# First unit's layer-norm statistics, inverse deviation, shift and normalisation split into two half-unit chains across Vector, GpSimd and Scalar

A Trainium2 kernel in raw Bass, reviewed for correctness before it was run.

## The reference

~~~python
import numpy as np
import jax
import jax.numpy as jnp
def _softmax(x, axis=-1):
    return jax.nn.softmax(x, axis=axis)
def _gelu(x):
    return jax.nn.gelu(x, approximate=True)
def _silu(x):
    return jax.nn.silu(x)
def _sigmoid(x):
    return jax.nn.sigmoid(x)
def _layernorm(x, axis=-1, eps=1e-05):
    m = jnp.mean(x, axis=axis, keepdims=True)
    v = jnp.var(x, axis=axis, keepdims=True)
    return (x - m) / jnp.sqrt(v + eps)
def _scatter_add(tgt, idx, src, axis=0):
    return tgt.at[idx].add(src)
def _segment_sum(src, seg, n):
    return jax.ops.segment_sum(src, seg, n)
kernel_name = 'mk_prb_d1_jaxref_r8_5249ec'
def setup_inputs(seed: int=0):
    np.random.seed(seed)
    _w = jnp.asarray
    def _L0_attn_setup():
        import jax, jax.numpy as jnp
        import numpy as np
        N_EMBD = 128
        BLOCK_SIZE = 256
        ATTN_SPAN = 32
        LN_EPS = 1e-05
        def _band_mask(T, span, dtype):
            ones = jnp.ones((T, T), dtype=dtype)
            return jnp.tril(ones, 0) * (1.0 - jnp.tril(ones, -span))
        def _layer_norm(h, w, b):
            mu = jnp.mean(h, axis=-1, keepdims=True)
            var = jnp.var(h, axis=-1, keepdims=True)
            return (h - mu) * jax.lax.rsqrt(var + LN_EPS) * w + b
        key = jax.random.key(seed)
        k_x, k_w, k_b, k_lw = jax.random.split(key, 4)
        B, T, C = (4, BLOCK_SIZE, N_EMBD)
        x = jax.random.normal(k_x, (B, T, C), dtype=jnp.float32)
        lim = 1.0 / np.sqrt(C)
        W_qkv = jax.random.uniform(k_w, (C, 3 * C), minval=-lim, maxval=lim, dtype=jnp.float32)
        b_qkv = jax.random.uniform(k_b, (3 * C,), minval=-lim, maxval=lim, dtype=jnp.float32)
        ln_w = jnp.ones((C,), dtype=jnp.float32)
        ln_b = jnp.zeros((C,), dtype=jnp.float32)
        return {'x': x, 'W_qkv': W_qkv, 'b_qkv': b_qkv, 'ln_w': ln_w, 'ln_b': ln_b}
    _L0_attn_in = _L0_attn_setup()
    def _L0_ffn_setup():
        import jax, jax.numpy as jnp
        import numpy as np
        INT4_QMAX = 7.0
        def simulate_quantize_int4(w):
            scale = jnp.max(jnp.abs(w)) / INT4_QMAX
            q = jnp.clip(jnp.round(w / scale), -8.0, 7.0)
            return q * scale
        key = jax.random.key(seed)
        k_x, k_w, k_bias, k_a, k_b = jax.random.split(key, 5)
        d_in, features, rank = (128, 128, 16)
        x = jax.random.normal(k_x, (4, 1024, d_in), dtype=jnp.float32)
        kernel = jax.random.normal(k_w, (d_in, features), dtype=jnp.float32)
        bias = jax.random.normal(k_bias, (features,), dtype=jnp.float32)
        a = jax.random.normal(k_a, (d_in, rank), dtype=jnp.float32) * (1.0 / np.sqrt(d_in))
        b = jax.random.normal(k_b, (rank, features), dtype=jnp.float32) * 0.01
        return {'x': x, 'kernel': kernel, 'bias': bias, 'a': a, 'b': b}
    _L0_ffn_in = _L0_ffn_setup()
    _d = {'L0_attn_x': _L0_attn_in['x'], 'L0_attn_W_qkv': _L0_attn_in['W_qkv'], 'L0_attn_b_qkv': _L0_attn_in['b_qkv'], 'L0_attn_ln_w': _L0_attn_in['ln_w'], 'L0_attn_ln_b': _L0_attn_in['ln_b'], 'L0_ffn_kernel': _L0_ffn_in['kernel'], 'L0_ffn_bias': _L0_ffn_in['bias'], 'L0_ffn_a': _L0_ffn_in['a'], 'L0_ffn_b': _L0_ffn_in['b']}
    _x0 = _d['L0_attn_x']
    _d['L0_attn_x'] = jax.random.normal(jax.random.fold_in(jax.random.key(seed), 1), (4, 1024, 128), dtype=_x0.dtype)
    del _x0
    return _d
def reference(L0_attn_x, L0_attn_W_qkv, L0_attn_b_qkv, L0_attn_ln_w, L0_attn_ln_b, L0_ffn_kernel, L0_ffn_bias, L0_ffn_a, L0_ffn_b):
    def _L0_attn_ref(x, W_qkv, b_qkv, ln_w, ln_b):
        import jax, jax.numpy as jnp
        import numpy as np
        N_EMBD = 128
        BLOCK_SIZE = 256
        ATTN_SPAN = 32
        LN_EPS = 1e-05
        def _band_mask(T, span, dtype):
            ones = jnp.ones((T, T), dtype=dtype)
            return jnp.tril(ones, 0) * (1.0 - jnp.tril(ones, -span))
        def _layer_norm(h, w, b):
            mu = jnp.mean(h, axis=-1, keepdims=True)
            var = jnp.var(h, axis=-1, keepdims=True)
            return (h - mu) * jax.lax.rsqrt(var + LN_EPS) * w + b
        B, T, C = x.shape
        qkv = x @ W_qkv + b_qkv
        q, k, v = jnp.split(qkv, 3, axis=-1)
        scale = np.sqrt(C * ATTN_SPAN).astype(np.float32)
        scores = jnp.einsum('bid,bjd->bij', q, k) / scale
        scores = scores * _band_mask(T, ATTN_SPAN, x.dtype)[None, :, :]
        out = jnp.einsum('bij,bjd->bid', scores, v)
        return _layer_norm(out, ln_w, ln_b)
    def _L0_ffn_ref(x, kernel, bias, a, b):
        import jax, jax.numpy as jnp
        import numpy as np
        INT4_QMAX = 7.0
        def simulate_quantize_int4(w):
            scale = jnp.max(jnp.abs(w)) / INT4_QMAX
            q = jnp.clip(jnp.round(w / scale), -8.0, 7.0)
            return q * scale
        w = simulate_quantize_int4(kernel)
        y = jnp.einsum('bsd,df->bsf', x, w) + bias
        lora = jnp.einsum('bsr,rf->bsf', jnp.einsum('bsd,dr->bsr', x, a), b)
        return y + lora
    x = L0_attn_x
    xn = _layernorm(x, axis=-1)
    x = x + _L0_attn_ref(xn, L0_attn_W_qkv, L0_attn_b_qkv, L0_attn_ln_w, L0_attn_ln_b) + _L0_ffn_ref(xn, L0_ffn_kernel, L0_ffn_bias, L0_ffn_a, L0_ffn_b)
    return x
_drawn_inputs = setup_inputs
def setup_inputs(seed=0):
    import zlib
    import numpy as np
    out = dict(_drawn_inputs(seed))
    spreads = {'L0_attn_ln_w': (1.0, 0.6), 'L0_attn_ln_b': (0.0, 0.8)}
    factors = {'L0_attn_b_qkv': 4.042, 'L0_ffn_a': 8.0, 'L0_ffn_b': 8.0}
    for name, (base, spread) in spreads.items():
        noise = np.random.default_rng([zlib.crc32(name.encode()), seed]).standard_normal(out[name].shape)
        drawn = base * np.exp(spread * noise) if base else spread * noise
        out[name] = jnp.asarray(drawn.astype(out[name].dtype))
    for name, factor in factors.items():
        out[name] = (out[name] * factor).astype(out[name].dtype)
    return out
~~~

## The kernel before

This version passed the check below.

~~~python
import concourse.bass as bass
from concourse import mybir
from contextlib import ExitStack
F32 = mybir.dt.float32
I32 = mybir.dt.int32
ALU = mybir.AluOpType
ACT = mybir.ActivationFunctionType
AX = mybir.AxisListType
def band_block_kernel(nc, x, w_qkv, b_qkv, ln_w, ln_b, w_ffn, bias_ffn, lora_a, lora_b, out):
    C = 128
    B, T, _ = x.shape
    TILES = 4
    UTOK = TILES * C
    HALFU = TILES // 2
    HTOK = HALFU * C
    HEAD = 2
    UNITS = T // UTOK
    SPAN = 32
    REACH = C + SPAN
    GROUPS = C // SPAN
    RANK = lora_a.shape[1]
    EPS = 1e-5
    SCORE_SCALE = 1.0 / float(C * SPAN) ** 0.5
    QMAX = 7.0
    ROUND = 12582912.0
    TOP12 = -4096
    EARLY = 1
    WARM = (9, 2, 0)
    assert UNITS == 2 and x.shape[2] == C
    x_v = x.rearrange("b (u k p) c -> b u p k c", u=UNITS, p=C)
    out_v = out.rearrange("b (u k p) c -> b u p k c", u=UNITS, p=C)
    with ExitStack() as ctx:
        def sb(name, shape, dt=F32):
            return ctx.enter_context(nc.sbuf_tensor(name, shape, dt))
        def pb(name, shape=(128, 512)):
            return ctx.enter_context(nc.psum_tensor(name, list(shape), F32))
        def sem(name):
            return ctx.enter_context(nc.semaphore(name))
        wqkv_sb = sb("wqkv_sb", [C, 3 * C])
        bqkv_rows = sb("bqkv_rows", [3, C])
        bias_share = sb("bias_share", [C, 3])
        bias_rows = sb("bias_rows", [2, C])
        wf_raw = sb("wf_raw", [C, C])
        a_sb = sb("a_sb", [C, RANK])
        b_sb = sb("b_sb", [RANK, C])
        lnw_b = sb("lnw_b", [C, C])
        ident = sb("ident", [C, C])
        centre = sb("centre", [C, C])
        ones = sb("ones", [C, C])
        inv_rows = sb("inv_rows", [2, C])
        mask = sb("mask", [C, REACH])
        minus_half = sb("minus_half", [C, TILES])
        eps_col = sb("eps_col", [C, TILES])
        qkvT = sb("qkvT", [C, 3 * C])
        warm_out = sb("warm_out", [C, 1])
        g_sb = sb("g_sb", [C, C])
        wv_sb = sb("wv_sb", [C, C])
        aT_sb = sb("aT_sb", [RANK, C])
        wf_sb = sb("wf_sb", [C, C])
        small = sb("small", [C, 12])
        amax, gmax, q0, e7a, e7, scale, rscale, nrscale, sc_hi, sc_lo = (small[:, n:n + 1] for n in range(10))
        dmax = sb("dmax", [C, C])
        quo = sb("quo", [C, C])
        quo_hi = sb("quo_hi", [C, C])
        quo_lo = sb("quo_lo", [C, C])
        res = sb("res", [C, 4, C])
        quo2 = sb("quo2", [C, C])
        qint = sb("qint", [C, C])
        qclip = sb("qclip", [C, C])
        wq4 = sb("wq4", [C, C])
        x_sb = sb("x_sb", [C, B * UNITS * TILES, C])
        stats = [sb(f"stats{h}", [C, TILES, 6]) for h in range(2)]
        meanvar = [sb(f"meanvar{h}", [C, TILES, 2]) for h in range(2)]
        vareps = [sb(f"vareps{h}", [C, TILES]) for h in range(2)]
        rstd = [sb(f"rstd{h}", [C, TILES]) for h in range(2)]
        mr = [sb(f"mr{h}", [C, TILES]) for h in range(2)]
        shift = [sb(f"shift{h}", [C, TILES]) for h in range(2)]
        xt = [sb(f"xt{h}", [C, TILES, C]) for h in range(2)]
        xt_carry = sb("xt_carry", [C, C])
        xtT = [sb(f"xtT{h}", [C, UTOK]) for h in range(2)]
        zT = [sb(f"zT{h}", [C, UTOK]) for h in range(2)]
        sm = [sb(f"sm{h}", [C, TILES, REACH]) for h in range(2)]
        sxT = [sb(f"sxT{h}", [C, UTOK]) for h in range(2)]
        sq_junk = sb("sq_junk", [C, TILES, C])
        ssq = [sb(f"ssq{h}", [C, TILES]) for h in range(2)]
        vareps2 = [sb(f"vareps2{h}", [C, TILES]) for h in range(2)]
        rstd2 = [sb(f"rstd2{h}", [C, TILES]) for h in range(2)]
        att = [sb(f"att{h}", [C, TILES, C]) for h in range(2)]
        xy = [sb(f"xy{h}", [C, TILES, C]) for h in range(2)]
        res_out = [sb(f"res_out{h}", [C, TILES, C]) for h in range(2)]
        w_ps = pb("w_ps")
        xT_ps = pb("xT_ps")
        z_ps = pb("z_ps")
        s_ps = [pb(f"s_ps{n}") for n in range(2)]
        sx_ps = pb("sx_ps")
        o_ps = [pb("o_ps"), w_ps]
        y_ps = pb("y_ps")
        qkvT_ps = (w_ps, xT_ps, y_ps)
        last_sx = (sx_ps, z_ps)
        last_o = (w_ps, xT_ps)
        last_y = (y_ps, s_ps[0])
        wqkv_in, bqkv_in, biasf_in, lnb_in, wf_in, a_in, b_in, lnw_in = (
            sem(n) for n in ("wqkv_in", "bqkv_in", "biasf_in", "lnb_in", "wf_in", "a_in", "b_in", "lnw_in"))
        x_first_in = sem("x_first_in")
        x_in = [sem(f"x_in{h}") for h in range(2)]
        stored = [sem(f"stored{h}") for h in range(2)]
        ones_set = sem("ones_set")
        ident_set = sem("ident_set")
        centre_set = sem("centre_set")
        mask_set = sem("mask_set")
        pool_chain = sem("pool_chain")
        s_ps_zeroed = sem("s_ps_zeroed")
        bias_done = sem("bias_done")
        bias_share_chain = sem("bias_share_chain")
        qkvT_done = sem("qkvT_done")
        qkvT_ready = sem("qkvT_ready")
        aT_done = sem("aT_done")
        aT_ready = sem("aT_ready")
        g_done = sem("g_done")
        g_ready = sem("g_ready")
        wv_done = sem("wv_done")
        wv_ready = sem("wv_ready")
        dmax_ready = sem("dmax_ready")
        gmax_done = sem("gmax_done")
        dve_chain = sem("dve_chain")
        wq4_ready = sem("wq4_ready")
        wf_done = sem("wf_done")
        wf_ready = sem("wf_ready")
        bn_done = sem("bn_done")
        stats_ready = sem("stats_ready")
        vareps_chain = sem("vareps_chain")
        rstd_ready = sem("rstd_ready")
        shift_chain = sem("shift_chain")
        shift_ready = sem("shift_ready")
        xt_head_ready = sem("xt_head_ready")
        xt_tail_ready = sem("xt_tail_ready")
        carry_ready = sem("carry_ready")
        xT_done = sem("xT_done")
        xtT_ready = sem("xtT_ready")
        z_done = sem("z_done")
        zT_ready = sem("zT_ready")
        s_done = sem("s_done")
        sm_ready = sem("sm_ready")
        sx_done = sem("sx_done")
        sxT_ready = sem("sxT_ready")
        o_done = sem("o_done")
        ssq_ready = sem("ssq_ready")
        rstd2_chain = sem("rstd2_chain")
        rstd2_ready = sem("rstd2_ready")
        att_ready = sem("att_ready")
        y_done = sem("y_done")
        xy_ready = sem("xy_ready")
        res_ready = [sem(f"res_ready{h}") for h in range(2)]
        half_sx_done = sem("half_sx_done")
        half_sxT_ready = sem("half_sxT_ready")
        half_o_done = sem("half_o_done")
        half_y_done = sem("half_y_done")
        half_ssq_ready = sem("half_ssq_ready")
        weighted = sem("weighted")
        def unit_of_x(i, h, k, count=1):
            first = (2 * i + h) * TILES + k
            if isinstance(first, int):
                return x_sb[:, first:first + count, :]
            return x_sb[:, bass.ds(first, count), :]
        block = ctx.enter_context(nc.Block())
        @block.sync
        def _(sp):
            sp.dma_start(x_sb[:, HALFU:TILES, :], x_v[0, 0, :, HALFU:TILES, :]).then_inc(x_in[0], 16)
            sp.dma_start(x_sb[:, TILES:2 * TILES, :], x_v[0, 1]).then_inc(x_in[1], 16)
            sp.dma_start(wf_raw[:, :], w_ffn).then_inc(wf_in, 16)
            for h in range(UNITS):
                sp.sem_inc(stored[h], 16)
            sp.wait_ge(x_in[0], 16)
            sp.dma_start(x_sb[:, 2 * TILES:3 * TILES, :], x_v[1, 0]).then_inc(x_in[0], 16)
            sp.dma_start(a_sb[:, :], lora_a).then_inc(a_in, 16)
            sp.dma_start(b_sb[:, :], lora_b).then_inc(b_in, 16)
            sp.dma_start(bias_rows[0:1, :], bias_ffn.rearrange("(a n) -> a n", a=1)).then_inc(biasf_in, 16)
            sp.dma_start(bias_rows[1:2, :], ln_b.rearrange("(a n) -> a n", a=1)).then_inc(lnb_in, 16)
            sp.wait_ge(x_in[1], 16)
            sp.dma_start(x_sb[:, 3 * TILES:4 * TILES, :], x_v[1, 1]).then_inc(x_in[1], 16)
            sp.dma_start(lnw_b[:, :], ln_w.rearrange("(a n) -> a n", a=1).to_broadcast([C, C])).then_inc(lnw_in, 16)
            with sp.Fori(2, B) as i:
                for h in range(UNITS):
                    sp.wait_ge(x_in[h], 16 * i)
                    sp.dma_start(x_sb[:, bass.ds((2 * i + h) * TILES, TILES), :], x_v[i, h]).then_inc(x_in[h], 16)
            with sp.Fori(0, B - 1) as i:
                for h in range(UNITS):
                    sp.wait_ge(res_ready[h], i + 1)
                    sp.dma_start(out_v[i, h], res_out[h][:, :, :]).then_inc(stored[h], 16)
            sp.wait_ge(res_ready[0], B)
            sp.dma_start(out_v[B - 1, 0], res_out[0][:, :, :]).then_inc(stored[0], 16)
            for n in range(2):
                half = slice(n * HALFU, (n + 1) * HALFU)
                sp.wait_ge(res_ready[1], B + n)
                sp.dma_start(out_v[B - 1, 1, :, half, :], res_out[1][:, half, :]).then_inc(stored[1], 16)
            sp.wait_ge(stored[0], 16 * (B + 1))
            sp.wait_ge(stored[1], 16 * (B + 2))
        @block.gpsimd
        def _(pool):
            nc.gpsimd.memset(ones[:, :], 1.0).then_inc(ones_set, 1)
            nc.gpsimd.memset(centre[:, :], -1.0 / C)
            nc.gpsimd.memset(inv_rows[:, :], 1.0 / C)
            nc.gpsimd.memset(ident[:, :], 0.0)
            nc.gpsimd.memset(minus_half[:, :], -0.5)
            nc.gpsimd.memset(eps_col[:, :], EPS)
            nc.gpsimd.memset(mask[:, :], 1.0).then_inc(pool_chain, 1)
            pool.wait_ge(pool_chain, 1)
            nc.gpsimd.affine_select(out=centre[:, :], in_=centre[:, :], compare_op=ALU.not_equal,
                                    fill=1.0 - 1.0 / C, base=0, pattern=[[-1, C]],
                                    channel_multiplier=1).then_inc(centre_set, 1)
            nc.gpsimd.affine_select(out=ident[:, :], in_=ident[:, :], compare_op=ALU.not_equal, fill=1.0,
                                    base=0, pattern=[[-1, C]], channel_multiplier=1).then_inc(ident_set, 1)
            nc.gpsimd.affine_select(out=mask[:, :], in_=mask[:, :], compare_op=ALU.is_ge, fill=0.0,
                                    base=0, pattern=[[1, REACH]], channel_multiplier=-1).then_inc(pool_chain, 1)
            pool.wait_ge(pool_chain, 2)
            nc.gpsimd.affine_select(out=mask[:, :], in_=mask[:, :], compare_op=ALU.is_ge, fill=0.0,
                                    base=SPAN - 1, pattern=[[-1, REACH]],
                                    channel_multiplier=1).then_inc(mask_set, 1)
            def inverse_deviation(i, h):
                u = 2 * i + h
                pool.wait_ge(stats_ready, u + 1)
                if not isinstance(u, int) or u >= 2:
                    pool.wait_ge(xt_head_ready, u - 1)
                nc.gpsimd.tensor_tensor(vareps[h][:, :], meanvar[h][:, :, 1], eps_col[:, :],
                                        ALU.add).then_inc(vareps_chain, 1)
                pool.wait_ge(vareps_chain, u + 1)
                nc.gpsimd.tensor_tensor(rstd[h][:, :], vareps[h][:, :], minus_half[:, :],
                                        ALU.pow).then_inc(rstd_ready, 1)
                if isinstance(u, int) and u == 0:
                    return
                pool.wait_ge(rstd_ready, u + 1)
                nc.gpsimd.tensor_tensor(mr[h][:, :], meanvar[h][:, :, 0], rstd[h][:, :],
                                        ALU.mult).then_inc(shift_chain, 1)
                pool.wait_ge(shift_chain, u + 1)
                nc.gpsimd.tensor_tensor(shift[h][:, :], ones[:, 0:TILES], mr[h][:, :],
                                        ALU.subtract).then_inc(shift_ready, 1)
            def second_norm(i, h):
                u = 2 * i + h
                pool.wait_ge(ssq_ready, u + 1)
                nc.gpsimd.tensor_tensor(vareps2[h][:, :], ssq[h][:, :], eps_col[:, :],
                                        ALU.add).then_inc(rstd2_chain, 1)
                pool.wait_ge(rstd2_chain, u + 1)
                nc.gpsimd.tensor_tensor(rstd2[h][:, :], vareps2[h][:, :], minus_half[:, :],
                                        ALU.pow).then_inc(rstd2_ready, 1)
            def finish(i, h):
                u = 2 * i + h
                pool.wait_ge(att_ready, u + 1)
                pool.wait_ge(xy_ready, u + 1)
                pool.wait_ge(stored[h], 16 * (i + 1))
                nc.gpsimd.tensor_tensor(res_out[h][:, :, :], att[h][:, :, :], xy[h][:, :, :],
                                        ALU.add).then_inc(res_ready[h], 1)
            for u in range(3):
                inverse_deviation(u // 2, u % 2)
            inverse_deviation(1, 1)
            second_norm(0, 0)
            with pool.Fori(0, B - 2) as i:
                inverse_deviation(i + 2, 0)
                finish(i, 0)
                second_norm(i, 1)
                inverse_deviation(i + 2, 1)
                finish(i, 1)
                second_norm(i + 1, 0)
            finish(B - 2, 0)
            second_norm(B - 2, 1)
            finish(B - 2, 1)
            second_norm(B - 1, 0)
            for n in range(2):
                half = slice(n * HALFU, (n + 1) * HALFU)
                pool.wait_ge(half_ssq_ready, n + 1)
                nc.gpsimd.tensor_tensor(vareps2[1][:, half], ssq[1][:, half], eps_col[:, half],
                                        ALU.add).then_inc(rstd2_chain, 1)
                pool.wait_ge(rstd2_chain, 2 * B + n)
                nc.gpsimd.tensor_tensor(rstd2[1][:, half], vareps2[1][:, half], minus_half[:, half],
                                        ALU.pow).then_inc(rstd2_ready, 1)
        @block.scalar
        def _(act):
            act.dma_start(x_sb[:, 0:HALFU, :], x_v[0, 0, :, 0:HALFU, :]).then_inc(x_first_in, 16)
            act.dma_start(wqkv_sb[:, :], w_qkv).then_inc(wqkv_in, 16)
            act.dma_start(bqkv_rows[:, :], b_qkv.rearrange("(n c) -> n c", c=C)).then_inc(bqkv_in, 16)
            act.wait_ge(ones_set, 1)
            nc.scalar.activation(warm_out[:, :], ones[:, 0:1], ACT.Square)
            def evacuate_xT(i, h):
                act.wait_ge(xT_done, 2 * i + h + 1)
                nc.scalar.activation(xtT[h][:, :], xT_ps[:, :], ACT.Copy).then_inc(xtT_ready, 1)
            def evacuate_z(i, h):
                act.wait_ge(z_done, 2 * i + h + 1)
                nc.scalar.activation(zT[h][:, :], z_ps[:, :], ACT.Copy).then_inc(zT_ready, 1)
            def evacuate_sx(i, h):
                act.wait_ge(sx_done, 2 * i + h + 1)
                nc.scalar.activation(sxT[h][:, :], sx_ps[:, :], ACT.Copy).then_inc(sxT_ready, 1)
            def square_sums(i, h):
                act.wait_ge(o_done, 2 * i + h + 1)
                for k in range(TILES):
                    last = nc.scalar.activation(sq_junk[:, k, :], o_ps[h][:, k * C:(k + 1) * C], ACT.Square,
                                                scale=float(C) ** -0.5,
                                                accum_out=ssq[h][:, k:k + 1])
                last.then_inc(ssq_ready, 1)
            def keep_carry(i):
                act.wait_ge(xt_tail_ready, 2 * i + 1)
                if not isinstance(i, int) or i > 0:
                    act.wait_ge(sx_done, 2 * i)
                nc.scalar.activation(xt_carry[:, :], xt[0][:, TILES - 1, :], ACT.Copy).then_inc(carry_ready, 1)
            def normalise(i, h, k, head=HEAD):
                if k == 0:
                    act.wait_ge(shift_ready, 2 * i + h + 1)
                ins = nc.scalar.activation(xt[h][:, k:k + 1, :], unit_of_x(i, h, k), ACT.Identity,
                                           scale=rstd[h][:, k:k + 1], bias=shift[h][:, k:k + 1])
                if k == head - 1:
                    ins.then_inc(xt_head_ready, 1)
            act.wait_ge(bias_done, 1)
            nc.scalar.activation(bias_share[:, :], z_ps[:, 0:3], ACT.Copy,
                                 scale=1.0 / C).then_inc(bias_share_chain, 1)
            act.wait_ge(bias_share_chain, 1)
            def evacuate_weights(n):
                act.wait_ge(qkvT_done, n + 1)
                nc.scalar.activation(qkvT[:, n * C:(n + 1) * C], qkvT_ps[n][:, 0:C], ACT.Identity,
                                     bias=bias_share[:, n:n + 1]).then_inc(qkvT_ready, 1)
            evacuate_weights(0)
            evacuate_weights(1)
            for k in range(HALFU):
                normalise(0, 0, k, HALFU)
            evacuate_weights(2)
            act.wait_ge(g_done, 1)
            nc.scalar.activation(g_sb[:, :], z_ps[:, 0:C], ACT.Copy, scale=SCORE_SCALE).then_inc(g_ready, 1)
            evacuate_xT(0, 0)
            for k in range(HEAD):
                normalise(0, 1, k)
            evacuate_z(0, 0)
            evacuate_xT(0, 1)
            act.wait_ge(wv_done, 1)
            nc.scalar.activation(wv_sb[:, :], o_ps[0][:, 0:C], ACT.Copy).then_inc(wv_ready, 1)
            act.wait_ge(aT_done, 1)
            nc.scalar.activation(aT_sb[:, :], y_ps[0:RANK, 0:C], ACT.Copy).then_inc(aT_ready, 1)
            keep_carry(0)
            def step(i, h, following, second, transposed=False):
                if following and not transposed:
                    evacuate_xT(*following)
                evacuate_sx(i, h)
                if second:
                    normalise(*second, 0)
                if following:
                    evacuate_z(*following)
                if second:
                    normalise(*second, 1)
                square_sums(i, h)
                if h and following:
                    keep_carry(i + 1)
            evacuate_z(0, 1)
            evacuate_sx(0, 0)
            for k in range(HEAD):
                normalise(1, 0, k)
            act.wait_ge(wf_done, 1)
            nc.scalar.activation(wf_sb[:, :], w_ps[:, 0:C], ACT.Copy).then_inc(wf_ready, 1)
            square_sums(0, 0)
            act.wait_ge(y_done, 1)
            evacuate_xT(1, 0)
            step(0, 1, (1, 0), (1, 1), transposed=True)
            with act.Fori(1, B - 1) as i:
                step(i, 0, (i, 1), (i + 1, 0))
                step(i, 1, (i + 1, 0), (i + 1, 1))
            step(B - 1, 0, (B - 1, 1), None)
            for n in range(2):
                act.wait_ge(half_sx_done, n + 1)
                nc.scalar.activation(sxT[1][:, n * HTOK:(n + 1) * HTOK], last_sx[n][:, 0:HTOK],
                                     ACT.Copy).then_inc(half_sxT_ready, 1)
            for n in range(2):
                act.wait_ge(half_o_done, n + 1)
                for k in range(HALFU):
                    col = n * HALFU + k
                    last = nc.scalar.activation(sq_junk[:, col, :], last_o[n][:, k * C:(k + 1) * C], ACT.Square,
                                                scale=float(C) ** -0.5, accum_out=ssq[1][:, col:col + 1])
                last.then_inc(half_ssq_ready, 1)
        @block.vector
        def _(dve):
            def link(count, ins, meanwhile=None):
                ins.then_inc(dve_chain, 1)
                if meanwhile:
                    meanwhile()
                dve.wait_ge(dve_chain, count)
            def moments(i, h, tiles=range(TILES)):
                if tiles[0] == 0:
                    dve.wait_ge(x_in[h], 16 * (i + 1))
                for k in tiles:
                    last = nc.vector.bn_stats(stats[h][:, k, :], unit_of_x(i, h, k))
                if k == TILES - 1:
                    last.then_inc(bn_done, 1)
            def aggregate(h, tiles=range(TILES)):
                for k in tiles:
                    last = nc.vector.bn_aggr(meanvar[h][:, k, :], stats[h][:, k, :])
                if k == TILES - 1:
                    last.then_inc(stats_ready, 1)
            def normalise(i, h, head=HEAD, aggregated=None):
                u = 2 * i + h
                if not isinstance(u, int) or u >= 2:
                    dve.wait_ge(sx_done, u - 1)
                    if h == 0:
                        dve.wait_ge(carry_ready, i)
                dve.wait_ge(shift_ready, u + 1)
                for k in range(head, TILES):
                    if k == TILES - 1 and aggregated:
                        dve.wait_ge(bn_done, 2 * aggregated[0] + aggregated[1] + 1)
                    last = nc.vector.tensor_scalar(xt[h][:, k:k + 1, :], unit_of_x(i, h, k), rstd[h][:, k:k + 1],
                                                   shift[h][:, k:k + 1], ALU.mult, ALU.add)
                last.then_inc(xt_tail_ready, 1)
            def mask_scores(i, h, n):
                dve.wait_ge(s_done, 2 * (2 * i + h) + n + 1)
                nc.vector.tensor_tensor(
                    sm[h][:, 2 * n:2 * n + 2, :],
                    s_ps[n][:, 0:2 * REACH].rearrange("p (k r) -> p k r", k=2),
                    mask[:, :].unsqueeze(1).to_broadcast([C, 2, REACH]), ALU.mult).then_inc(sm_ready, 1)
            def add_residual(i, h):
                dve.wait_ge(y_done, 2 * i + h + 1)
                nc.vector.tensor_tensor(xy[h][:, :, :], y_ps[:, :].rearrange("p (k c) -> p k c", k=TILES),
                                        unit_of_x(i, h, 0, TILES), ALU.add).then_inc(xy_ready, 1)
            def second_norm(i, h):
                dve.wait_ge(rstd2_ready, 2 * i + h + 1)
                for k in range(TILES):
                    last = nc.vector.scalar_tensor_tensor(att[h][:, k, :], o_ps[h][:, k * C:(k + 1) * C],
                                                          rstd2[h][:, k:k + 1], lnw_b[:, :], ALU.mult, ALU.mult)
                last.then_inc(att_ready, 1)
            def weight(i, h, n, tiles, bank):
                nc.vector.tensor_tensor(att[h][:, n:n + tiles, :],
                                        bank[:, 0:tiles * C].rearrange("p (k c) -> p k c", k=tiles),
                                        lnw_b[:, :].unsqueeze(1).to_broadcast([C, tiles, C]),
                                        ALU.mult).then_inc(weighted, 1)
            def finish(h, n, tiles, sums, count):
                dve.wait_ge(rstd2_ready, count)
                for k in range(tiles):
                    last = nc.vector.scalar_tensor_tensor(res_out[h][:, n + k, :], att[h][:, n + k, :],
                                                          rstd2[h][:, n + k:n + k + 1], sums[:, k, :],
                                                          ALU.mult, ALU.add)
                last.then_inc(res_ready[h], 1)
            nc.vector.memset(s_ps[0][:, :], 0.0)
            nc.vector.memset(s_ps[1][:, :], 0.0).then_inc(s_ps_zeroed, 1)
            dve.wait_ge(x_first_in, 16)
            for k in range(TILES):
                if k == HALFU:
                    dve.wait_ge(x_in[0], 16)
                last = nc.vector.bn_stats(stats[0][:, k, :], x_sb[:, k, :])
            last.then_inc(bn_done, 1)
            dve.wait_ge(bn_done, 1)
            aggregate(0)
            moments(0, 1, range(HALFU))
            dve.wait_ge(wf_in, 16)
            link(1, nc.vector.tensor_reduce(amax, wf_raw[:, :], AX.X, ALU.max, apply_absolute_value=True),
                 lambda: moments(0, 1, range(HALFU, TILES)))
            dve.wait_ge(ident_set, 1)
            nc.vector.tensor_scalar(dmax[:, :], ident[:, :], amax, None, ALU.mult).then_inc(dmax_ready, 1)
            dve.wait_ge(bn_done, 2)
            dve.wait_ge(rstd_ready, 1)
            nc.vector.scalar_tensor_tensor(mr[0][:, :], meanvar[0][:, :, 0], -1.0, rstd[0][:, :],
                                           ALU.mult, ALU.mult).then_inc(shift_chain, 1)
            aggregate(1, range(HALFU))
            dve.wait_ge(shift_chain, 1)
            nc.vector.tensor_scalar(shift[0][:, :], mr[0][:, :], 1.0, None, ALU.add).then_inc(shift_ready, 1)
            aggregate(1, range(HALFU, TILES))
            normalise(0, 0, HALFU)
            dve.wait_ge(gmax_done, 1)
            link(2, nc.vector.tensor_reduce(gmax, sx_ps[:, 0:C], AX.X, ALU.max))
            link(3, nc.vector.tensor_scalar(q0, gmax, 1.0 / QMAX, None, ALU.mult), lambda: moments(1, 0, range(0, 1)))
            link(4, nc.vector.scalar_tensor_tensor(e7a, q0, -(QMAX + 1.0), gmax, ALU.mult, ALU.add),
                 lambda: moments(1, 0, range(1, 2)))
            link(5, nc.vector.tensor_tensor(e7, e7a, q0, ALU.add), lambda: moments(1, 0, range(2, 3)))
            link(6, nc.vector.scalar_tensor_tensor(scale, e7, 1.0 / QMAX, q0, ALU.mult, ALU.add),
                 lambda: moments(1, 0, range(3, 4)))
            dve.wait_ge(bn_done, 3)
            link(7, nc.vector.reciprocal(rscale, scale), lambda: aggregate(0, range(0, 2)))
            nc.vector.tensor_scalar(nrscale, rscale, -1.0, None, ALU.mult)
            link(8, nc.vector.tensor_scalar(sc_hi.bitcast(I32), scale.bitcast(I32), TOP12, None, ALU.bitwise_and),
                 lambda: aggregate(0, range(2, 4)))
            nc.vector.tensor_tensor(sc_lo, scale, sc_hi, ALU.subtract)
            link(9, nc.vector.tensor_scalar(quo[:, :], wf_raw[:, :], rscale, None, ALU.mult), lambda: normalise(0, 1))
            link(10, nc.vector.tensor_scalar(quo_hi[:, :].bitcast(I32), quo[:, :].bitcast(I32), TOP12, None,
                                             ALU.bitwise_and))
            nc.vector.scalar_tensor_tensor(res[:, 0, :], quo_hi[:, :], sc_hi, wf_raw[:, :], ALU.mult, ALU.subtract)
            link(11, nc.vector.tensor_tensor(quo_lo[:, :], quo[:, :], quo_hi[:, :], ALU.subtract))
            dve.wait_ge(mask_set, 1)
            mask_scores(0, 0, 0)
            link(12, nc.vector.scalar_tensor_tensor(res[:, 1, :], quo_hi[:, :], sc_lo, res[:, 0, :], ALU.mult, ALU.add),
                 lambda: mask_scores(0, 0, 1))
            link(13, nc.vector.scalar_tensor_tensor(res[:, 2, :], quo_lo[:, :], sc_hi, res[:, 1, :], ALU.mult, ALU.add))
            link(14, nc.vector.scalar_tensor_tensor(res[:, 3, :], quo_lo[:, :], sc_lo, res[:, 2, :], ALU.mult, ALU.add))
            link(15, nc.vector.scalar_tensor_tensor(quo2[:, :], res[:, 3, :], nrscale, quo[:, :], ALU.mult, ALU.add),
                 lambda: normalise(1, 0))
            link(16, nc.vector.tensor_scalar(qint[:, :], quo2[:, :], ROUND, ROUND, ALU.add, ALU.subtract))
            link(17, nc.vector.tensor_scalar(qclip[:, :], qint[:, :], QMAX, -QMAX - 1.0, ALU.min, ALU.max))
            nc.vector.tensor_scalar(wq4[:, :], qclip[:, :], scale, None, ALU.mult).then_inc(wq4_ready, 1)
            def step(i, h, before, following, second, third):
                if third:
                    moments(*third)
                if second:
                    normalise(*second, aggregated=third)
                if third:
                    aggregate(third[1])
                if before:
                    second_norm(*before)
                for n in range(2):
                    mask_scores(*following, n)
                add_residual(i, h)
            dve.wait_ge(lnw_in, 16)
            mask_scores(0, 1, 0)
            moments(1, 1)
            mask_scores(0, 1, 1)
            dve.wait_ge(bn_done, 4)
            aggregate(1)
            add_residual(0, 0)
            with dve.Fori(0, B - 2) as i:
                step(i, 1, (i, 0), (i + 1, 0), (i + 1, 1), (i + 2, 0))
                step(i + 1, 0, (i, 1), (i + 1, 1), (i + 2, 0), (i + 2, 1))
            step(B - 2, 1, (B - 2, 0), (B - 1, 0), (B - 1, 1), None)
            second_norm(B - 2, 1)
            for n in range(2):
                mask_scores(B - 1, 1, n)
            dve.wait_ge(ssq_ready, 2 * B - 1)
            weight(B - 1, 0, 0, TILES, o_ps[0])
            add_residual(B - 1, 0)
            dve.wait_ge(weighted, 1)
            dve.wait_ge(xy_ready, 2 * B - 1)
            dve.wait_ge(stored[0], 16 * B)
            finish(0, 0, TILES, xy[0], 2 * B - 1)
            dve.wait_ge(half_ssq_ready, 1)
            weight(B - 1, 1, 0, HALFU, last_o[0])
            dve.wait_ge(half_ssq_ready, 2)
            weight(B - 1, 1, HALFU, HALFU, last_o[1])
            dve.wait_ge(weighted, 3)
            dve.wait_ge(stored[1], 16 * B)
            for n in range(2):
                dve.wait_ge(half_y_done, n + 1)
                finish(1, n * HALFU, HALFU, last_y[n][:, 0:HTOK].rearrange("p (k c) -> p k c", k=HALFU), 2 * B + n)
        @block.tensor
        def _(pe):
            def used(counter, u):
                if not isinstance(u, int) or u > 0:
                    pe.wait_ge(counter, u)
            def transpose_unit(i, h):
                u = 2 * i + h
                pe.wait_ge(xt_head_ready, u + 1)
                pe.wait_ge(xt_tail_ready, u + 1)
                used(xtT_ready, u)
                for k in range(TILES):
                    last = nc.tensor.transpose(xT_ps[:, k * C:(k + 1) * C], xt[h][:, k, :], ident[:, :])
                last.then_inc(xT_done, 1)
            def project_z(i, h):
                u = 2 * i + h
                pe.wait_ge(xtT_ready, u + 1)
                used(zT_ready, u)
                nc.tensor.matmul(z_ps[:, :], g_sb[:, :], xtT[h][:, :], start=True, stop=True).then_inc(z_done, 1)
            def scores(i, h):
                u = 2 * i + h
                pe.wait_ge(zT_ready, u + 1)
                for n in range(2):
                    used(sm_ready, 2 * u - 1 + n)
                    for k in (2 * n, 2 * n + 1):
                        for a in range(GROUPS):
                            key = k * C + a * SPAN
                            queries = min(2 * SPAN, UTOK - key)
                            col = (k - 2 * n) * REACH + a * SPAN
                            last = nc.tensor.matmul(s_ps[n][a * SPAN:(a + 1) * SPAN, col:col + queries],
                                                    xtT[h][:, key:key + SPAN], zT[h][:, key:key + queries],
                                                    start=True, stop=True, tile_position=(0, a * SPAN))
                    if n == 1 and h == 1:
                        last = nc.tensor.matmul(s_ps[1][C - SPAN:C, REACH + C:2 * REACH], xtT[0][:, UTOK - SPAN:UTOK],
                                                zT[1][:, 0:SPAN], start=True, stop=True,
                                                tile_position=(0, C - SPAN))
                    last.then_inc(s_done, 1)
            def mix_tokens(i, h):
                u = 2 * i + h
                pe.wait_ge(sm_ready, 2 * u + 2)
                used(sxT_ready, u)
                if h:
                    pe.wait_ge(carry_ready, i + 1)
                for k in range(TILES):
                    queries = min(REACH, UTOK - k * C)
                    last = nc.tensor.matmul(sx_ps[:, k * C:k * C + queries], xt[h][:, k, :], sm[h][:, k, 0:queries],
                                            start=(k == 0), stop=(k == TILES - 1 and not h), skip_group_check=True)
                if h:
                    last = nc.tensor.matmul(sx_ps[:, 0:SPAN], xt_carry[:, :], sm[h][:, TILES - 1, C:REACH],
                                            start=False, stop=True, skip_group_check=True)
                last.then_inc(sx_done, 1)
            def attention_out(i, h):
                u = 2 * i + h
                pe.wait_ge(sxT_ready, u + 1)
                used(att_ready, u - 1)
                for k in range(TILES):
                    last = nc.tensor.matmul(o_ps[h][:, k * C:(k + 1) * C], sxT[h][:, k * C:(k + 1) * C], wv_sb[:, :],
                                            start=True, stop=True)
                last.then_inc(o_done, 1)
            def ffn(i, h, tiles=range(TILES)):
                u = 2 * i + h
                if tiles[0] == 0:
                    used(xy_ready, u)
                for k in tiles:
                    last = nc.tensor.matmul(y_ps[:, k * C:(k + 1) * C], xtT[h][:, k * C:(k + 1) * C], wf_sb[:, :],
                                            start=True, stop=True)
                if k == TILES - 1:
                    last.then_inc(y_done, 1)
            def keep_busy(count, bank):
                for _ in range(count):
                    nc.tensor.matmul(bank[:, 0:C], ones[:, :], ones[:, :], start=True, stop=True)
            pe.wait_ge(ones_set, 1)
            keep_busy(WARM[0], o_ps[0])
            pe.wait_ge(centre_set, 1)
            pe.wait_ge(wqkv_in, 16)
            for n in range(3):
                nc.tensor.matmul(qkvT_ps[n][:, 0:C], wqkv_sb[:, n * C:(n + 1) * C], centre[:, :],
                                 start=True, stop=True).then_inc(qkvT_done, 1)
                if n == 0:
                    pe.wait_ge(bqkv_in, 16)
                    pe.wait_ge(ident_set, 1)
                    nc.tensor.matmul(z_ps[:, 0:3], bqkv_rows[:, :], ident[0:3, 0:3],
                                     start=True, stop=True).then_inc(bias_done, 1)
            pe.wait_ge(dmax_ready, 1)
            nc.tensor.matmul(sx_ps[:, 0:C], ones[:, :], dmax[:, :], start=True, stop=True).then_inc(gmax_done, 1)
            pe.wait_ge(qkvT_ready, 2)
            nc.tensor.matmul(z_ps[:, 0:C], qkvT[:, 0:C], qkvT[:, C:2 * C], start=True, stop=True).then_inc(g_done, 1)
            keep_busy(WARM[1], w_ps)
            pe.wait_ge(ident_set, 1)
            transpose_unit(0, 0)
            pe.wait_ge(qkvT_ready, 3)
            nc.tensor.matmul(o_ps[0][:, 0:C], qkvT[:, 2 * C:3 * C], centre[:, :], start=True, stop=True).then_inc(wv_done, 1)
            pe.wait_ge(a_in, 16)
            nc.tensor.matmul(y_ps[0:RANK, 0:C], a_sb[:, :], centre[:, :], start=True, stop=True).then_inc(aT_done, 1)
            keep_busy(WARM[2], w_ps)
            pe.wait_ge(g_ready, 1)
            project_z(0, 0)
            transpose_unit(0, 1)
            pe.wait_ge(s_ps_zeroed, 1)
            scores(0, 0)
            project_z(0, 1)
            pe.wait_ge(aT_ready, 1)
            pe.wait_ge(b_in, 16)
            pe.wait_ge(biasf_in, 16)
            pe.wait_ge(lnb_in, 16)
            nc.tensor.matmul(w_ps[:, 0:C], aT_sb[:, :], b_sb[:, :], start=True, stop=False)
            nc.tensor.matmul(w_ps[:, 0:C], inv_rows[:, :], bias_rows[:, :], start=False, stop=False)
            pe.wait_ge(gmax_done, 1)
            pe.wait_ge(dve_chain, 2)
            mix_tokens(0, 0)
            scores(0, 1)
            pe.wait_ge(wv_ready, 1)
            attention_out(0, 0)
            pe.wait_ge(wq4_ready, 1)
            nc.tensor.matmul(w_ps[:, 0:C], centre[:, :], wq4[:, :], start=False, stop=True).then_inc(wf_done, 1)
            transpose_unit(1, 0)
            pe.wait_ge(wf_ready, 1)
            ffn(0, 0)
            def step(i, h, following, transposed=False):
                if not transposed:
                    transpose_unit(*following)
                mix_tokens(i, h)
                project_z(*following)
                ffn(i, h, range(EARLY))
                attention_out(i, h)
                scores(*following)
                ffn(i, h, range(EARLY, TILES))
            step(0, 1, (1, 0), transposed=True)
            with pe.Fori(0, B - 2) as i:
                step(i + 1, 0, (i + 1, 1))
                step(i + 1, 1, (i + 2, 0))
            step(B - 1, 0, (B - 1, 1))
            pe.wait_ge(sm_ready, 4 * B)
            pe.wait_ge(carry_ready, B)
            pe.wait_ge(sxT_ready, 2 * B - 1)
            pe.wait_ge(zT_ready, 2 * B)
            for n in range(2):
                first = n * HALFU
                spill = xt_carry[:, :] if n == 0 else xt[1][:, first - 1, :]
                spill_tile = (first - 1) % TILES
                nc.tensor.matmul(last_sx[n][:, 0:REACH], xt[1][:, first, :], sm[1][:, first, :],
                                 start=True, stop=False, skip_group_check=True)
                nc.tensor.matmul(last_sx[n][:, 0:SPAN], spill, sm[1][:, spill_tile, C:REACH],
                                 start=False, stop=False, skip_group_check=True)
                nc.tensor.matmul(last_sx[n][:, C:HTOK], xt[1][:, first + 1, :], sm[1][:, first + 1, 0:C],
                                 start=False, stop=True, skip_group_check=True).then_inc(half_sx_done, 1)
            pe.wait_ge(att_ready, 2 * B - 2)
            for n in range(2):
                pe.wait_ge(half_sxT_ready, n + 1)
                for k in range(HALFU):
                    col = n * HTOK + k * C
                    last = nc.tensor.matmul(last_o[n][:, k * C:(k + 1) * C], sxT[1][:, col:col + C], wv_sb[:, :],
                                            start=True, stop=True)
                last.then_inc(half_o_done, 1)
            pe.wait_ge(xy_ready, 2 * B - 1)
            for n in range(2):
                for k in range(HALFU):
                    tile = n * HALFU + k
                    cols = slice(k * C, (k + 1) * C)
                    nc.tensor.matmul(last_y[n][:, cols], xtT[1][:, tile * C:(tile + 1) * C], wf_sb[:, :],
                                     start=True, stop=False)
                    last = nc.tensor.matmul(last_y[n][:, cols], ident[:, :], x_sb[:, (2 * B - 1) * TILES + tile, :],
                                            start=False, stop=True)
                last.then_inc(half_y_done, 1)
_INS = ['L0_attn_x', 'L0_attn_W_qkv', 'L0_attn_b_qkv', 'L0_attn_ln_w', 'L0_attn_ln_b',
        'L0_ffn_kernel', 'L0_ffn_bias', 'L0_ffn_a', 'L0_ffn_b']
_OUTS = [((4, 1024, 128), 'float32')]
def kernel(**inputs):
    import numpy as _np
    import concourse.bacc as _bacc
    from concourse import mybir as _mybir
    from concourse.bass_utils import run_bass_kernel_spmd as _run
    nc = _bacc.Bacc("TRN2", target_bir_lowering=False, num_devices=1)
    arrays, args = {}, []
    for name in _INS:
        a = _np.ascontiguousarray(inputs[name])
        arrays[f"in_{name}_dram"] = a
        args.append(nc.dram_tensor(f"in_{name}_dram", a.shape, _mybir.dt.from_np(a.dtype), kind="ExternalInput").ap())
    for i, (shape, dtype) in enumerate(_OUTS):
        dt = _mybir.dt.from_np(_np.dtype(dtype))
        args.append(nc.dram_tensor(f"out_{i}_dram", shape, dt, kind="ExternalOutput").ap())
    band_block_kernel(nc, *args)
    r = _run(nc, [arrays], core_ids=[0])
    got = tuple(r.results[0][f"out_{i}_dram"] for i in range(len(_OUTS)))
    return got[0]
~~~

## The change

The first unit's normalisation is on the start-up critical path, so the change runs it as two half-unit chains. Tiles 0–1 go through bn_stats, bn_aggr and the GpSimd power while tiles 2–3 are still arriving or being measured. Within each half Scalar normalises the even tile and Vector the odd one. The first half gets its own semaphores, and the second half uses the ordinary per-unit ones so that later counts stay unchanged.

~~~diff
--- before.py
+++ after.py
@@ -150,8 +150,14 @@
         att_ready = sem("att_ready")
         y_done = sem("y_done")
         xy_ready = sem("xy_ready")
         res_ready = [sem(f"res_ready{h}") for h in range(2)]
+        half_bn_done = (sem("first_bn_done"), bn_done)
+        half_stats_ready = (sem("first_stats_ready"), stats_ready)
+        half_vareps_chain = (sem("first_vareps_chain"), vareps_chain)
+        half_rstd_ready = (sem("first_rstd_ready"), rstd_ready)
+        half_shift_chain = (sem("first_shift_chain"), shift_chain)
+        half_shift_ready = (sem("first_shift_ready"), shift_ready)
         half_sx_done = sem("half_sx_done")
         half_sxT_ready = sem("half_sxT_ready")
         half_o_done = sem("half_o_done")
         half_y_done = sem("half_y_done")
@@ -225,16 +231,22 @@
                                         ALU.add).then_inc(vareps_chain, 1)
                 pool.wait_ge(vareps_chain, u + 1)
                 nc.gpsimd.tensor_tensor(rstd[h][:, :], vareps[h][:, :], minus_half[:, :],
                                         ALU.pow).then_inc(rstd_ready, 1)
-                if isinstance(u, int) and u == 0:
-                    return
                 pool.wait_ge(rstd_ready, u + 1)
                 nc.gpsimd.tensor_tensor(mr[h][:, :], meanvar[h][:, :, 0], rstd[h][:, :],
                                         ALU.mult).then_inc(shift_chain, 1)
                 pool.wait_ge(shift_chain, u + 1)
                 nc.gpsimd.tensor_tensor(shift[h][:, :], ones[:, 0:TILES], mr[h][:, :],
                                         ALU.subtract).then_inc(shift_ready, 1)
+            def first_inverse_deviation(n):
+                half = slice(n * HALFU, (n + 1) * HALFU)
+                pool.wait_ge(half_stats_ready[n], 1)
+                nc.gpsimd.tensor_tensor(vareps[0][:, half], meanvar[0][:, half, 1], eps_col[:, half],
+                                        ALU.add).then_inc(half_vareps_chain[n], 1)
+                pool.wait_ge(half_vareps_chain[n], 1)
+                nc.gpsimd.tensor_tensor(rstd[0][:, half], vareps[0][:, half], minus_half[:, half],
+                                        ALU.pow).then_inc(half_rstd_ready[n], 1)
             def second_norm(i, h):
                 u = 2 * i + h
                 pool.wait_ge(ssq_ready, u + 1)
                 nc.gpsimd.tensor_tensor(vareps2[h][:, :], ssq[h][:, :], eps_col[:, :],
@@ -249,9 +261,13 @@
                 pool.wait_ge(stored[h], 16 * (i + 1))
                 nc.gpsimd.tensor_tensor(res_out[h][:, :, :], att[h][:, :, :], xy[h][:, :, :],
                                         ALU.add).then_inc(res_ready[h], 1)
             for u in range(3):
-                inverse_deviation(u // 2, u % 2)
+                if u == 0:
+                    for n in range(2):
+                        first_inverse_deviation(n)
+                else:
+                    inverse_deviation(u // 2, u % 2)
             inverse_deviation(1, 1)
             second_norm(0, 0)
             with pool.Fori(0, B - 2) as i:
                 inverse_deviation(i + 2, 0)
@@ -314,12 +330,15 @@
             def evacuate_weights(n):
                 act.wait_ge(qkvT_done, n + 1)
                 nc.scalar.activation(qkvT[:, n * C:(n + 1) * C], qkvT_ps[n][:, 0:C], ACT.Identity,
                                      bias=bias_share[:, n:n + 1]).then_inc(qkvT_ready, 1)
-            evacuate_weights(0)
-            evacuate_weights(1)
-            for k in range(HALFU):
-                normalise(0, 0, k, HALFU)
+            for n in range(2):
+                evacuate_weights(n)
+                act.wait_ge(half_shift_ready[n], 1)
+                k = n * HALFU
+                last = nc.scalar.activation(xt[0][:, k:k + 1, :], x_sb[:, k:k + 1, :], ACT.Identity,
+                                            scale=rstd[0][:, k:k + 1], bias=shift[0][:, k:k + 1])
+            last.then_inc(xt_head_ready, 1)
             evacuate_weights(2)
             act.wait_ge(g_done, 1)
             nc.scalar.activation(g_sb[:, :], z_ps[:, 0:C], ACT.Copy, scale=SCORE_SCALE).then_inc(g_ready, 1)
             evacuate_xT(0, 0)
@@ -431,31 +450,50 @@
                                                           ALU.mult, ALU.add)
                 last.then_inc(res_ready[h], 1)
             nc.vector.memset(s_ps[0][:, :], 0.0)
             nc.vector.memset(s_ps[1][:, :], 0.0).then_inc(s_ps_zeroed, 1)
+            def first_moments(k):
+                ins = nc.vector.bn_stats(stats[0][:, k, :], x_sb[:, k, :])
+                if k % HALFU == HALFU - 1:
+                    ins.then_inc(half_bn_done[k // HALFU], 1)
+            def first_aggregate(n):
+                dve.wait_ge(half_bn_done[n], 1)
+                for k in range(n * HALFU, (n + 1) * HALFU):
+                    last = nc.vector.bn_aggr(meanvar[0][:, k, :], stats[0][:, k, :])
+                last.then_inc(half_stats_ready[n], 1)
+            def first_normalise(n, meanwhile):
+                half = slice(n * HALFU, (n + 1) * HALFU)
+                dve.wait_ge(half_rstd_ready[n], 1)
+                nc.vector.scalar_tensor_tensor(mr[0][:, half], meanvar[0][:, half, 0], -1.0, rstd[0][:, half],
+                                               ALU.mult, ALU.mult).then_inc(half_shift_chain[n], 1)
+                meanwhile()
+                dve.wait_ge(half_shift_chain[n], 1)
+                nc.vector.tensor_scalar(shift[0][:, half], mr[0][:, half], 1.0, None,
+                                        ALU.add).then_inc(half_shift_ready[n], 1)
+                k = n * HALFU + 1
+                dve.wait_ge(half_shift_ready[n], 1)
+                last = nc.vector.tensor_scalar(xt[0][:, k:k + 1, :], x_sb[:, k:k + 1, :], rstd[0][:, k:k + 1],
+                                               shift[0][:, k:k + 1], ALU.mult, ALU.add)
+                if n == 1:
+                    last.then_inc(xt_tail_ready, 1)
             dve.wait_ge(x_first_in, 16)
-            for k in range(TILES):
-                if k == HALFU:
-                    dve.wait_ge(x_in[0], 16)
-                last = nc.vector.bn_stats(stats[0][:, k, :], x_sb[:, k, :])
-            last.then_inc(bn_done, 1)
-            dve.wait_ge(bn_done, 1)
-            aggregate(0)
+            first_moments(0)
+            first_moments(1)
+            dve.wait_ge(x_in[0], 16)
+            first_moments(2)
+            first_aggregate(0)
+            first_moments(3)
+            first_aggregate(1)
             moments(0, 1, range(HALFU))
             dve.wait_ge(wf_in, 16)
-            link(1, nc.vector.tensor_reduce(amax, wf_raw[:, :], AX.X, ALU.max, apply_absolute_value=True),
-                 lambda: moments(0, 1, range(HALFU, TILES)))
+            nc.vector.tensor_reduce(amax, wf_raw[:, :], AX.X, ALU.max, apply_absolute_value=True).then_inc(dve_chain, 1)
+            first_normalise(0, lambda: moments(0, 1, range(HALFU, HALFU + 1)))
+            moments(0, 1, range(HALFU + 1, TILES))
+            dve.wait_ge(dve_chain, 1)
             dve.wait_ge(ident_set, 1)
             nc.vector.tensor_scalar(dmax[:, :], ident[:, :], amax, None, ALU.mult).then_inc(dmax_ready, 1)
             dve.wait_ge(bn_done, 2)
-            dve.wait_ge(rstd_ready, 1)
-            nc.vector.scalar_tensor_tensor(mr[0][:, :], meanvar[0][:, :, 0], -1.0, rstd[0][:, :],
-                                           ALU.mult, ALU.mult).then_inc(shift_chain, 1)
-            aggregate(1, range(HALFU))
-            dve.wait_ge(shift_chain, 1)
-            nc.vector.tensor_scalar(shift[0][:, :], mr[0][:, :], 1.0, None, ALU.add).then_inc(shift_ready, 1)
-            aggregate(1, range(HALFU, TILES))
-            normalise(0, 0, HALFU)
+            first_normalise(1, lambda: aggregate(1))
             dve.wait_ge(gmax_done, 1)
             link(2, nc.vector.tensor_reduce(gmax, sx_ps[:, 0:C], AX.X, ALU.max))
             link(3, nc.vector.tensor_scalar(q0, gmax, 1.0 / QMAX, None, ALU.mult), lambda: moments(1, 0, range(0, 1)))
             link(4, nc.vector.scalar_tensor_tensor(e7a, q0, -(QMAX + 1.0), gmax, ALU.mult, ALU.add),
~~~

## The check

The check is the build for the chip, then a run in the instruction-level simulator with its race detector on. The run must end, and the outputs must be finite and agree with the reference within bounds. The ways it can end:

A. it passes
B. a data race: two accesses to the same memory (SBUF, PSUM or DRAM) that nothing orders, a PSUM bank conflict among them
C. a semaphore race: a wait that different increments can meet, or an increment or clear that is not ordered with a wait and can change what the wait sees
D. deadlock or hang: instructions wait on each other for ever, whether the build finds the cycle, the simulator stops, or the run times out
E. NaN or inf turns up in an output or on the way
F. wrong values: finite, but they differ from the reference by more than the check allows
G. a read of memory that was never written or still holds another tile's data, or an access out of bounds
H. the build refuses the kernel: no space, an operand or instruction that the hardware rules do not allow, or a check of the builder such as low-precision accumulation
I. the chip stops the program with an error

## The review, before the run

**Counts, first half.** `first_bn_done`, `first_stats_ready`, `first_vareps_chain`, `first_rstd_ready`, `first_shift_chain` and `first_shift_ready` each get one increment from one engine and are only waited on at 1. They are safe.

**Counts, second half.**
- `bn_done` is 1 after `first_moments(3)` and 2 after `moments(0, 1, range(HALFU + 1, TILES))`. The range `(2, 3)` adds nothing.
- `stats_ready` is 1 after `first_aggregate(1)` and 2 after `aggregate(1)`.
- `vareps_chain` and `rstd_ready` come from GpSimd alone: 1 for unit 0, 2 for unit 1.
- `dve_chain` still reaches 1 before `link(2, ...)`.
- `xt_head_ready` and `xt_tail_ready` each rise once for unit 0, as `transpose_unit(0, 0)` and `inverse_deviation(1, 0)` expect.

**Data, safe.**
- Scalar writes tiles 0 and 2 of `xt[0]`, Vector writes 1 and 3, and PE waits for both semaphores.
- `x_sb` tiles 0–1 are covered by `x_first_in` and tiles 2–3 by `x_in[0]`, both waited on by Vector before the statistics that lead to Scalar's waits.
- `aggregate(1)` reads `stats[1]` after `dve.wait_ge(bn_done, 2)`.
- `meanvar[0]` is ordered for Vector's second read by the trip through GpSimd.
- Reuse of `rstd[0]`, `shift[0]` and `mr[0]` by unit 2 waits for `stats_ready` 3 and `xt_head_ready` 1, both after the last unit-0 reader.

**Deadlock.** Scalar now waits for `first_shift_ready` between `evacuate_weights(0)` and `evacuate_weights(1)`. That chain needs only Vector and GpSimd, which need nothing from Scalar at that point. No cycle exists.

**Shapes and numerics.** The `half` slices are [128, 2] and the tiles normalised are [128, 1, 128], and the arithmetic is unchanged.

**Least trusted: `shift_ready`, shared by Vector (unit 0) and GpSimd (unit 1).** The old code issued the unit-0 shift, which increments `shift_ready`, before `aggregate(1, range(HALFU, TILES))`, which raised `stats_ready` to 2. In-order completion on Vector therefore put its increment ahead of anything GpSimd did for unit 1.

The new call is `first_normalise(1, lambda: aggregate(1))`. Its order is:
1. the `mr` product, which increments `shift_chain`;
2. all of `aggregate(1)`, so `stats_ready` becomes 2;
3. the wait on `shift_chain`;
4. the shift `tensor_scalar`, which increments `shift_ready`.

From step 2, GpSimd's `inverse_deviation(0, 1)` is free. It needs `stats_ready` 2, `vareps_chain` 2, `rstd_ready` 2 and `shift_chain` 2. The last needs Vector's step 1, already complete. GpSimd then increments `shift_ready`, and nothing orders that against step 4.

Two waits take the first increment as unit 0's:
- Scalar's `act.wait_ge(half_shift_ready[n], 1)` with n = 1, before it reads `shift[0][:, 2:3]`;
- Vector's `dve.wait_ge(half_shift_ready[n], 1)`, before it reads `shift[0][:, 3:4]`.

GpSimd's increment for `shift[1]` can satisfy either one. Scalar could then read an unwritten or half-written `shift[0]`. Vector could read its own result too early; the Trainium skill's VectorE page says a same-engine read-after-write is not safe without a semaphore.

In likely timing Vector wins, with one tiny op against four dependent GpSimd ops, so the values would probably be right. The ordering is still absent, and a detector that checks which increments can meet a wait should report it.

**`shift_chain` has the same two writers but holds.** GpSimd's increment requires `stats_ready` 2, raised by a Vector instruction that completes after the `mr` product. Value 1 is therefore always Vector's. Waits for `shift_ready` 2 need both increments and are also sound.

A repair would keep the last bn_aggr of unit 1 after the unit-0 shift, or give unit 0's second half its own `shift_ready`.

Chances: A 13%, B 8%, C 73%, D 2%, E 1%, F 1%, G 1%, H 1%, I 0%.
Forecast: C

## The result

The version failed with a semaphore race.

~~~text
SemaphoreRace: Pool (I-170) increments semaphore 140:shift_ready from 1 to 2 and is not ordered after DVE (I-498)'s wait for it >= 1, which can be met by DVE (I-496) (incremented it to 1) and also by this update: on hardware the wait may pass after either.
~~~

## The repair

A later version passed the same check. Against the failing version:

~~~diff
--- before.py
+++ after.py
@@ -492,7 +492,8 @@
             dve.wait_ge(ident_set, 1)
             nc.vector.tensor_scalar(dmax[:, :], ident[:, :], amax, None, ALU.mult).then_inc(dmax_ready, 1)
             dve.wait_ge(bn_done, 2)
-            first_normalise(1, lambda: aggregate(1))
+            first_normalise(1, lambda: aggregate(1, range(HALFU)))
+            aggregate(1, range(HALFU, TILES))
             dve.wait_ge(gmax_done, 1)
             link(2, nc.vector.tensor_reduce(gmax, sx_ps[:, 0:C], AX.X, ALU.max))
             link(3, nc.vector.tensor_scalar(q0, gmax, 1.0 / QMAX, None, ALU.mult), lambda: moments(1, 0, range(0, 1)))
~~~

## Why

**The fault.** `half_shift_ready = (sem("first_shift_ready"), shift_ready)` makes the second half of unit 0 signal on `shift_ready`. Unit 1's shift on GpSimd uses the same semaphore. Vector increments it for unit 0 and GpSimd for unit 1, so a wait for 1 means "unit 0's shift is written" only if Vector's increment must come first.

The call `first_normalise(1, lambda: aggregate(1))` loses that order. Counted out for n = 1, Vector issues:

1. the `mr[0]` product, which raises `shift_chain` to 1;
2. all four `bn_aggr` of `aggregate(1)`, the last raising `stats_ready` from 1 to 2;
3. `dve.wait_ge(half_shift_chain[n], 1)`;
4. the shift `tensor_scalar`, which increments `shift_ready`;
5. `dve.wait_ge(half_shift_ready[n], 1)`, then the normalisation of tile 3.

GpSimd's `inverse_deviation(0, 1)` (u = 1) waits for `stats_ready` 2, `vareps_chain` 2, `rstd_ready` 2 and `shift_chain` 2. Step 2 gives the first. GpSimd's own instructions supply the rest, together with the increments from unit 0 that are already made. It then increments `shift_ready`. None of these waits depends on step 4 or step 5.

The tool's message fits. DVE (I-496) is step 4, which took the semaphore to 1. DVE (I-498)'s wait is step 5, the only Vector wait for `shift_ready` at 1. Pool (I-170) is unit 1's shift. In the simulated run Vector came first, since Pool moved the value from 1 to 2. The complaint is that nothing forces this.

Scalar's `act.wait_ge(half_shift_ready[n], 1)` for n = 1 is exposed in the same way by the code. The message does not name it.

**Why the earlier version passed.** It shared `shift_ready` in the same way, but issued the unit-0 shift before `aggregate(1, range(HALFU, TILES))`. `stats_ready` 2 therefore came from a later Vector instruction, and GpSimd's increment was ordered after Vector's. The Vector wait for 1, inside `normalise(0, 0, HALFU)`, stood after that aggregate, and the version still passed. Ordering the second increment after the first was therefore enough there. Ordering it after the wait was not required.

**The repair.** The callback becomes `aggregate(1, range(HALFU))`. It ends at k = 1, so it does not increment `stats_ready`. The added line `aggregate(1, range(HALFU, TILES))` runs after the whole of `first_normalise(1, ...)`.

`stats_ready` reaches 2 only after Vector has made its own `shift_ready` increment and passed the wait for it. GpSimd cannot start unit 1 before that, so the first increment is always Vector's, for Scalar's wait as well. This is a cure: the missing order now exists. Both changed lines are needed, and nothing else differs.

**Not settled.** The exact rule of the detector is not printed. Whether it would have reported Scalar's wait next is also unknown. `shift_chain` has the same two writers, but GpSimd's increment needs `stats_ready` 2, which follows the `mr[0]` product on Vector. It was not reported.

## On a chip

By the code, a chip could let GpSimd's increment release Scalar or Vector before `shift[0][:, 2:4]` is written, which could give wrong normalised values in tiles 2 and 3 of the first unit. It would take GpSimd's four dependent operations finishing before Vector's one small shift, so harm looks unlikely; no chip run is shown, and this rests on the code alone.

## The review in hindsight

The review forecast C and named the semaphore, the two writers and the Vector wait that the tool reported. The deciding step was listing Vector's order inside `first_normalise(1, lambda: aggregate(1))` and noting "From step 2, GpSimd's `inverse_deviation(0, 1)` is free." It then listed GpSimd's four waits and concluded that nothing orders GpSimd's increment against the shift.

Comparing with the earlier version's order showed what had been lost. The same test cleared `shift_chain`, which the tool did not report. The later version follows the first of its two suggested repairs: it holds back the last two bn_aggr of unit 1, until after the unit-0 normalisation as well as the shift. Its view that Vector would probably win fits the message, where Vector's increment took the value to 1. No real flaw is visible.

## What to carry to other kernels

When two engines increment one counting semaphore, each wait below the final count that relies on a particular increment needs a chain of waits and program order that puts that increment first. In a change that moves work into a gap between a producer's steps, look for an increment in the moved work that releases the other engine. Here two `bn_aggr` moved ahead of the shift, and the one that raises `stats_ready` broke the order, although every total count stayed right.
